# A change to a kernel

A Trainium2 kernel in Tile for eight cores. Each change is traced through the code before it is run; then its result is given, and at the end why.

## The inputs

From the reference program:

~~~python
kernel_name = 'mk_vit_tower_d1_tok_img1024_r4_d8f67f'
~~~

The reference program's inputs, by name, type and shape, before any split over the cores:

~~~text
x: bfloat16 [16, 3, 96, 96]
L0_tok_W: bfloat16 [256, 768]
L0_tok_b: bfloat16 [256]
L0_tok_class_token: bfloat16 [1, 1, 256]
L0_tok_pos_embedding: bfloat16 [1, 37, 256]
L0_attn_w_q: bfloat16 [256, 256]
L0_attn_w_k: bfloat16 [256, 256]
L0_attn_w_v: bfloat16 [256, 256]
L0_attn_w_o: bfloat16 [256, 256]
L0_attn_rel_emb: bfloat16 [65, 16]
L0_ffn_gate_w: bfloat16 [32, 256]
L0_ffn_gate_bias: bfloat16 [32]
L0_ffn_w_gate: bfloat16 [32, 128, 256]
L0_ffn_w_up: bfloat16 [32, 128, 256]
L0_ffn_w_down: bfloat16 [32, 256, 128]
L0_ffn_sh_gate: bfloat16 [256, 256]
L0_ffn_sh_up: bfloat16 [256, 256]
L0_ffn_sh_down: bfloat16 [256, 256]
~~~

## The kernel

This version passes the check below. Lines that stand in the diff are not repeated here, as marked.

~~~python
import numpy as np
import ml_dtypes
from concourse import mybir
import concourse.bass as bass
ALL = ("core_a", "core_b", "hbm")
ACT = mybir.ActivationFunctionType
# ... lines 7 to 12 stand in the diff
T = 74
def input_shard_spec():
    return {
        "x": (ALL, None, None, None),
        "L0_ffn_w_gate": (ALL, None, None),
        "L0_ffn_w_up": (ALL, None, None),
        "L0_ffn_w_down": (ALL, None, None),
    }
def _tables():
    cb = np.zeros((128, 384), np.float32)
    p = np.arange(128)
    cb[:, 0:128] = np.eye(128)
    cb[p, 128 + (p ^ 1)] = 1.0
    cb[p, 256 + p // 16] = 1.0
    t = np.arange(T)
    for j in range(L):
        cb[j, 266 + t] = (t % L == j)
    cb[37, 266 + t] = (t % L >= 1)
    cb[38, 266 + t] = (t % L == 0)
    k = np.arange(L)
    cb[:L, 340:340 + L] = np.where(k[:, None] <= k[None, :], 0.0, -1e30)
    cf = np.zeros((128, 152), np.float32)
    d = p % 16
    inv = (1.0 / np.float32(10000.0) ** (np.arange(0, 16, 2, dtype=np.float32) / 16)).astype(np.float32)
    ang = (t // 2).astype(np.float32)[None, :] * inv[d // 2][:, None]
    cf[:, 0:T] = np.cos(ang)
    cf[:, T:2 * T] = np.sin(ang) * np.where(d % 2 == 0, -1.0, 1.0)[:, None]
    for e in range(2):
        cf[:, 148 + e] = ((p // 16) % 2 == e)
    return cb.astype(ml_dtypes.bfloat16), cf
def kernel(tc, ins, outs):
    nc = tc.nc
    out = outs[0]
    G = [list(range(8))]
# ... lines 47 to 65 stand in the diff
        pb = tile([39, 256], BF, "pb")
# ... lines 67 to 107 stand in the diff
            if ev[0] % 2:
                nc.vector.tensor_copy(out=o, in_=i)
            else:
# ... lines 111 to 384 stand in the diff
            cc.wait_inc(cc.sems[0], inc, acquire=[fin[:]])
        nc.sync.dma_start(out=out.rearrange("(r b) s d -> (b s) r d", b=2), in_=fin[:])
~~~

## The check

Each version is built for the chip and then run in the instruction-level simulator with its race detector on. The run must end, and the outputs must be finite and agree with the reference within bounds. A version can fail by a data race, a semaphore race, a deadlock, NaN or inf, wrong values, a read of memory that it has not written, or a refusal by the build. The simulator fills memory that was never written with NaN and refuses most reads of bytes that still belong to an earlier tile. Tile gives a tile its slot at its first write; tiles of one tag take their slots in the order in which the code first writes them, while other ready work may be reordered; a deadlock over slots is found when the kernel is built. The race detector takes semaphore waits and drains, with what follows from them, as order. Queue order serves between TensorE's matmuls and transposes, except in the row-tile case below; on another engine it does not order a compute instruction's write after an earlier compute instruction's read, whatever the distance. It also counts as data races, when nothing orders them, two engines on one PSUM bank and 32-partition quadrant, reads included; two matmuls from different row tiles of one tiling mode into one bank and quadrant; and two Pool instructions in which different Q7 cores both read or both write the same 16 partitions, the cores being counted from each operand's start partition. A wait on an engine's compute instruction covers its earlier compute instructions. Most reads of SBUF or PSUM bytes last written under another tensor's name are refused, padding included.

## Change 1, to the kernel above

~~~diff
--- before.py
+++ after.py
@@ -7,6 +7,7 @@
 OP = mybir.AluOpType
 AX = mybir.AxisListType
 BF = mybir.dt.bfloat16
+HF = mybir.dt.float16
 F32 = mybir.dt.float32
 RANGES = [(0, 12), (12, 12), (24, 13)]
 L = 37
@@ -47,19 +48,23 @@
     cb_np, cf_np = _tables()
     cb_d = nc.inline_tensor(cb_np)
     cf_d = nc.inline_tensor(cf_np)
-    with tc.sbuf_pool(name="sb", bufs=1) as sb:
+    with tc.sbuf_pool(name="sb", bufs=1) as sb, tc.psum_pool(name="ps", bufs=1) as ps:
         def tile(shape, dt, name):
             return sb.tile(shape, dt, name=name)
-        xr = tile([128, 2, L, 16], BF, "xr")
-        nc.gpsimd.memset(xr[:], 0.0)
+        def bank(tag, bufs=1):
+            return ps.tile([128, 512], F32, name=tag, bufs=bufs)
+        wn = tile([128, 2, 768], BF, "wn")
+        nc.sync.dma_start(out=wn[:], in_=ins["L0_tok_W"].rearrange("(a p) k -> p a k", p=128))
         cb = tile([128, 384], BF, "cb")
         nc.scalar.dma_start(out=cb[:], in_=cb_d[:])
-        wn = tile([128, 2, 768], BF, "wn")
-        nc.sync.dma_start(out=wn[:], in_=ins["L0_tok_W"].rearrange("(a p) k -> p a k", p=128))
+        eps = tile([T, 1], F32, "eps")
+        xr = tile([128, 2, L, 16], BF, "xr")
+        nc.vector.memset(xr[:, :, 0, :], 0.0)
+        nc.vector.memset(xr[32:64, :, 1:L, 0:8].bitcast(F32), 0.0)
         x = ins["x"]
-        for b in range(2):
-            for c in range(3):
-                eng = nc.sync if (3 * b + c) % 2 == 0 else nc.scalar
+        for c in range(3):
+            for b in range(2):
+                eng = nc.sync if b == 0 else nc.scalar
                 eng.dma_start(
                     out=xr[16 * c:16 * c + 16, b, 1:L, :].rearrange("p (g n) w -> p g (n w)", g=6),
                     in_=x[b, c].rearrange("(g p) w -> p g w", p=16))
@@ -67,41 +72,46 @@
         nc.gpsimd.dma_start(out=pb[0:37, :], in_=ins["L0_tok_pos_embedding"][0])
         nc.gpsimd.dma_start(out=pb[37:38, :], in_=ins["L0_tok_b"].rearrange("(a d) -> a d", a=1))
         nc.gpsimd.dma_start(out=pb[38:39, :], in_=ins["L0_tok_class_token"][0])
+        qn = {}
+        for i, w in enumerate("qkvo"):
+            qn[w] = tile([128, 2, 256], BF, "w%sn" % w)
+        for w, eng in zip("qkv", (nc.sync, nc.sync, nc.scalar)):
+            eng.dma_start(out=qn[w][:], in_=ins["L0_attn_w_" + w].rearrange("(a p) k -> p a k", p=128))
+        egn = tile([128, 4, 256], BF, "egn")
+        eun = tile([128, 4, 256], BF, "eun")
+        edn = tile([128, 4, 2, 128], BF, "edn")
+        nc.sync.dma_start(out=egn[:], in_=ins["L0_ffn_w_gate"].rearrange("e i h -> i e h"))
+        nc.sync.dma_start(out=eun[:], in_=ins["L0_ffn_w_up"].rearrange("e i h -> i e h"))
+        nc.sync.dma_start(out=edn[:], in_=ins["L0_ffn_w_down"].rearrange("e (a p) i -> p e a i", p=128))
         relx = tile([73, 16], BF, "relx")
         nc.gpsimd.memset(relx[:], 0.0)
         rel = ins["L0_attn_rel_emb"]
         nc.gpsimd.dma_start(out=relx[0:4, :], in_=rel[0:1, :].to_broadcast([4, 16]))
         nc.gpsimd.dma_start(out=relx[4:69, :], in_=rel[:, :])
-        qn = {}
-        for i, w in enumerate("qkvo"):
-            qn[w] = tile([128, 2, 256], BF, "w%sn" % w)
-            (nc.sync if i % 2 == 0 else nc.scalar).dma_start(
-                out=qn[w][:], in_=ins["L0_attn_w_" + w].rearrange("(a p) k -> p a k", p=128))
         cf = tile([128, 152], F32, "cf")
-        nc.scalar.dma_start(out=cf[:], in_=cf_d[:])
+        nc.gpsimd.dma_start(out=cf[:], in_=cf_d[:])
+        nc.sync.dma_start(out=qn["o"][:], in_=ins["L0_attn_w_o"].rearrange("(a p) k -> p a k", p=128))
         gwn = tile([32, 256], BF, "gwn")
         nc.sync.dma_start(out=gwn[:], in_=ins["L0_ffn_gate_w"][:, :])
         gbias = tile([T, 32], BF, "gbias")
-        nc.scalar.dma_start(out=gbias[:], in_=ins["L0_ffn_gate_bias"].rearrange("(a e) -> a e", a=1).to_broadcast([T, 32]))
-        egn = tile([128, 4, 256], BF, "egn")
-        eun = tile([128, 4, 256], BF, "eun")
-        edn = tile([128, 4, 2, 128], BF, "edn")
-        nc.sync.dma_start(out=egn[:], in_=ins["L0_ffn_w_gate"].rearrange("e i h -> i e h"))
-        nc.scalar.dma_start(out=eun[:], in_=ins["L0_ffn_w_up"].rearrange("e i h -> i e h"))
-        nc.sync.dma_start(out=edn[:], in_=ins["L0_ffn_w_down"].rearrange("e (a p) i -> p e a i", p=128))
+        nc.sync.dma_start(out=gbias[:], in_=ins["L0_ffn_gate_bias"].rearrange("(a e) -> a e", a=1).to_broadcast([T, 32]))
         sgn = tile([128, 2, 256], BF, "sgn")
         sun = tile([128, 2, 256], BF, "sun")
         sdn = tile([128, 2, 256], BF, "sdn")
-        nc.scalar.dma_start(out=sgn[:], in_=ins["L0_ffn_sh_gate"].rearrange("(a p) k -> p a k", p=128))
+        nc.sync.dma_start(out=sgn[:], in_=ins["L0_ffn_sh_gate"].rearrange("(a p) k -> p a k", p=128))
         nc.sync.dma_start(out=sun[:], in_=ins["L0_ffn_sh_up"].rearrange("(a p) k -> p a k", p=128))
-        nc.scalar.dma_start(out=sdn[:], in_=ins["L0_ffn_sh_down"].rearrange("(a p) k -> p a k", p=128))
+        nc.sync.dma_start(out=sdn[:], in_=ins["L0_ffn_sh_down"].rearrange("(a p) k -> p a k", p=128))
+        dummy = tile([1, 2], F32, "dummy")
+        nc.gpsimd.memset(dummy[:], 0.0)
+        nc.scalar.activation(dummy[:, 0:1], dummy[:, 1:2], ACT.Exp)
         ident = cb[:, 0:128]
-        eps = tile([T, 1], F32, "eps")
-        nc.vector.memset(eps[:], 1e-5)
-        ones = tile([37, 32], BF, "ones")
-        nc.vector.memset(ones[:], 1.0)
+        mhalf = tile([T, 1], F32, "mhalf")
+        nc.gpsimd.memset(mhalf[:], -0.5)
+        ones = tile([37, 2], HF, "ones")
+        nc.gpsimd.memset(ones[:], 1.0)
         sbf = tile([37, 1280], BF, "sbf")
         nc.gpsimd.memset(sbf[:, 1184:1280], 0.0)
+        identh = tile([128, 128], HF, "identh")
         ev = [0]
         def evac(o, i):
             ev[0] += 1
@@ -111,274 +121,284 @@
                 nc.scalar.copy(o, i)
         def mm(o, l, r, s, e):
             nc.tensor.matmul(o, lhsT=l, rhs=r, start=s, stop=e, skip_group_check=True)
-        with tc.psum_pool(name="psA", bufs=1) as ps:
-            wT = tile([112, 8, 256], BF, "wT")
-            for b in range(2):
-                nc.vector.tensor_copy(out=xr[64:112, b, :, 0:8], in_=xr[0:48, b, :, 8:16])
-            for jp in range(4):
-                pt = ps.tile([128, 512], F32, name="pt", bufs=3)
-                nc.vector.memset(pt[32:64, :], 0.0)
-                for s in range(2):
-                    for jj in range(2):
-                        for a in range(2):
-                            j = 8 * s + 2 * jp + jj
-                            mm(pt[64 * s:64 * s + 48, jj * 256 + a * 128:jj * 256 + a * 128 + 128], wn[:, a, j::16], ident, jj + a == 0, jj + a == 2)
-                evac(wT[:, 2 * jp:2 * jp + 2, :].rearrange("p a d -> p (a d)"), pt[0:112, :])
-            ph = ps.tile([T, 256], F32, name="ph")
-            mm(ph[:], cb[0:39, 266:340], pb[:], True, False)
-            for j in range(8):
-                mm(ph[:], xr[0:112, :, :, j].rearrange("p b n -> p (b n)"), wT[:, j, :], False, j == 7)
-            h = tile([T, 256], F32, "h")
-            nc.scalar.copy(h[:], ph[:])
-            def layernorm(src, nm):
-                st = tile([T, 6], F32, nm + "st")
-                mv = tile([T, 2], F32, nm + "mv")
-                rs = tile([T, 1], F32, nm + "rs")
-                hn = tile([T, 256], BF, nm + "hn")
-                nc.vector.bn_stats(out=st[:], in_=src)
-                nc.vector.bn_aggr(out=mv[:], in_=st[:])
-                ln = tile([T, 1], F32, nm + "ln")
-                nc.scalar.activation(ln[:], mv[:, 1:2], ACT.Ln, bias=eps[:])
-                nc.scalar.activation(rs[:], ln[:], ACT.Exp, scale=-0.5)
-                nc.vector.tensor_scalar(out=hn[:], in0=src, scalar1=mv[:, 0:1], scalar2=rs[:], op0=OP.subtract, op1=OP.mult)
-                return hn
-            def transposed(hn, nm, pool):
-                pt = pool.tile([128, 512], F32, name="pt", bufs=3)
-                for a in range(2):
-                    mm(pt[:, a * T:(a + 1) * T], hn[:, a * 128:(a + 1) * 128], ident[0:T, 0:T], a == 0, a == 1)
-                hT = tile([128, 2, T], BF, nm)
-                nc.vector.tensor_copy(out=hT[:].rearrange("p a (q b) -> p a b q", b=2), in_=pt[:, 0:2 * T].rearrange("p (a b q) -> p a b q", a=2, b=2))
-                return hT
-            qkT = {}
-            for w in "qk":
-                qkT[w] = tile([128, 2, 2, 2, 128], BF, "w%sT" % w)
+        def layernorm(src, nm):
+            st = tile([T, 6], F32, nm + "st")
+            mv = tile([T, 2], F32, nm + "mv")
+            ve = tile([T, 1], F32, nm + "ve")
+            rs = tile([T, 1], F32, nm + "rs")
+            hn = tile([T, 256], HF, nm + "hn")
+            nc.vector.bn_stats(out=st[:], in_=src)
+            nc.vector.bn_aggr(out=mv[:], in_=st[:])
+            nc.vector.tensor_scalar(out=ve[:], in0=mv[:, 1:2], scalar1=1e-5, scalar2=None, op0=OP.add)
+            nc.gpsimd.tensor_tensor(out=rs[:], in0=ve[:], in1=mhalf[:], op=OP.pow)
+            nc.vector.tensor_scalar(out=hn[:], in0=src, scalar1=mv[:, 0:1], scalar2=rs[:], op0=OP.subtract, op1=OP.mult)
+            return hn
+        wT = tile([112, 8, 256], BF, "wT")
+        pts = []
+        for jp in range(4):
+            pt = bank("pt", 3) if jp < 3 else bank("E")
+            nc.vector.memset(pt[32:64, :], 0.0)
+            pts.append(pt)
+        nc.vector.tensor_copy(out=identh[:], in_=ident)
+        for jp in range(4):
+            pt = pts[jp]
+            for s in range(2):
+                for jj in range(2):
+                    for a in range(2):
+                        j = 8 * s + 2 * jp + jj
+                        mm(pt[64 * s:64 * s + 48, jj * 256 + a * 128:jj * 256 + a * 128 + 128], wn[:, a, j::16], ident, jj + a == 0, jj + a == 2)
+            evac(wT[:, 2 * jp:2 * jp + 2, :].rearrange("p a d -> p (a d)"), pt[0:112, :])
+        for b in range(2):
+            nc.vector.tensor_copy(out=xr[64:112, b, :, 0:8], in_=xr[0:48, b, :, 8:16])
+        phb = bank("A")
+        ph = phb[0:T, 0:256]
+        mm(ph, cb[0:39, 266:340], pb[:], True, False)
+        for j in range(8):
+            mm(ph, xr[0:112, :, :, j].rearrange("p b n -> p (b n)"), wT[:, j, :], False, j == 7)
+        hn = layernorm(ph, "l1")
+        h = tile([T, 256], F32, "h")
+        nc.scalar.copy(h[:], ph)
+        hT = tile([128, 2, T], HF, "hT")
+        pt = bank("A")
+        for a in range(2):
+            mm(pt[:, a * T:(a + 1) * T], hn[:, a * 128:(a + 1) * 128], identh[0:T, 0:T], a == 0, a == 1)
+        nc.vector.tensor_copy(out=hT[:].rearrange("p a (q b) -> p a b q", b=2), in_=pt[:, 0:2 * T].rearrange("p (a b q) -> p a b q", a=2, b=2))
+        qkT = {}
+        for w in "qk":
+            qkT[w] = tile([128, 2, 2, 2, 128], HF, "w%sT" % w)
+            for cc in range(2):
+                pt = bank("pt", 3)
+                for hf in range(2):
+                    mm(pt[:, hf * 256:(hf + 1) * 256], qn[w][:, hf, cc * 128:(cc + 1) * 128], cb[:, 0:256], hf == 0, hf == 1)
+                o = qkT[w][:, cc].rearrange("p a b d -> p (a b d)")
+                if w == "q":
+                    nc.scalar.mul(o, pt[:], 0.25)
+                else:
+                    evac(o, pt[:])
+        wvT = tile([128, 2, 256], HF, "wvT")
+        pt = bank("pt", 3)
+        for cc in range(2):
+            for a in range(2):
+                mm(pt[:, cc * 256 + a * 128:cc * 256 + a * 128 + 128], qn["v"][:, a, cc * 128:(cc + 1) * 128], ident, cc + a == 0, cc + a == 2)
+        evac(wvT[:].rearrange("p a d -> p (a d)"), pt[:])
+        pA, pB, pv = bank("B"), bank("C"), bank("D")
+        for v, pq in enumerate((pA, pB)):
+            for i, (w, hf) in enumerate((("q", 0), ("q", 1), ("k", 0), ("k", 1))):
                 for cc in range(2):
-                    pt = ps.tile([128, 512], F32, name="pt", bufs=3)
-                    for hf in range(2):
-                        mm(pt[:, hf * 256:(hf + 1) * 256], qn[w][:, hf, cc * 128:(cc + 1) * 128], cb[:, 0:256], hf == 0, hf == 1)
-                    o = qkT[w][:, cc].rearrange("p a b d -> p (a b d)")
-                    if w == "q":
-                        nc.scalar.mul(o, pt[:], 0.25)
-                    else:
-                        evac(o, pt[:])
-            wvT = tile([128, 2, 256], BF, "wvT")
-            pt = ps.tile([128, 512], F32, name="pt", bufs=3)
+                    mm(pq[:, i * T:(i + 1) * T], qkT[w][:, cc, hf, v, :], hT[:, cc, :], i + cc == 0, i == 3 and cc == 1)
+        for b in range(2):
             for cc in range(2):
-                for a in range(2):
-                    mm(pt[:, cc * 256 + a * 128:cc * 256 + a * 128 + 128], qn["v"][:, a, cc * 128:(cc + 1) * 128], ident, cc + a == 0, cc + a == 2)
-            evac(wvT[:].rearrange("p a d -> p (a d)"), pt[:])
-            woM = tile([128, 2, 2, 256], BF, "woM")
-            pt = ps.tile([128, 512], F32, name="pt", bufs=3)
-            for hf in range(2):
-                for a in range(2):
-                    mm(pt[:, hf * 256 + a * 128:hf * 256 + a * 128 + 128], qn["o"][:, a, hf * 128:(hf + 1) * 128], ident, hf + a == 0, hf + a == 2)
-            for e in range(2):
-                nc.vector.tensor_scalar(out=woM[:, :, e, :], in0=pt[:].rearrange("p (a d) -> p a d", a=2), scalar1=cf[:, 148 + e:149 + e], scalar2=None, op0=OP.mult)
-            relT = tile([128, 73], BF, "relT")
-            pr = ps.tile([128, 512], F32, name="pt", bufs=3)
-            relx8 = tile([73, 8, 16], BF, "relx8")
-            nc.vector.tensor_copy(out=relx8[:], in_=relx[:, :].unsqueeze(1).to_broadcast([73, 8, 16]))
-            mm(pr[:, 0:73], relx8[:].rearrange("p a d -> p (a d)"), ident[0:73, 0:73], True, True)
-            evac(relT[:], pr[:, 0:73])
-            RT = tile([37, L, 32], BF, "RT")
-            for q0 in range(0, L, 16):
-                n = min(16, L - q0)
-                pr = ps.tile([128, 512], F32, name="pt", bufs=3)
-                for q in range(q0, q0 + n):
-                    mm(pr[0:37, (q - q0) * 32:(q - q0 + 1) * 32], ident[0:73, 36 - q:73 - q], relx[:, :].unsqueeze(1).to_broadcast([73, 2, 16]), q == q0, q == q0 + n - 1)
-                evac(RT[:, q0:q0 + n, :].rearrange("p a d -> p (a d)"), pr[0:37, 0:n * 32])
-            gwT = tile([128, 2, 32], BF, "gwT")
-            pr = ps.tile([128, 512], F32, name="pt", bufs=3)
-            for a in range(2):
-                mm(pr[:, a * 32:(a + 1) * 32], gwn[:, a * 128:(a + 1) * 128], ident[0:32, 0:32], a == 0, a == 1)
-            evac(gwT[:].rearrange("p a d -> p (a d)"), pr[:, 0:64])
-            hn = layernorm(ph[:], "l1")
-            hT = transposed(hn, "hT1", ps)
-            pA = ps.tile([128, 4, T], F32, name="pA")
-            pB = ps.tile([128, 4, T], F32, name="pB")
-            for v, pq in enumerate((pA, pB)):
-                for i, (w, hf) in enumerate((("q", 0), ("q", 1), ("k", 0), ("k", 1))):
-                    for cc in range(2):
-                        mm(pq[:, i, :], qkT[w][:, cc, hf, v, :], hT[:, cc, :], i + cc == 0, i == 3 and cc == 1)
-            pv = ps.tile([37, 2, 256], F32, name="pv")
-            for b in range(2):
-                for cc in range(2):
-                    mm(pv[:, b, :], hT[:, cc, b::2], wvT[:, cc, :], b + cc == 0, b + cc == 2)
-            V = tile([37, 2, 256], BF, "V")
-            nc.scalar.copy(V[:], pv[:])
-            t1 = tile([128, 4, T], F32, "t1")
-            t2 = tile([128, 4, T], F32, "t2")
-            qk = tile([128, 4, T], BF, "qk")
-            nc.vector.tensor_tensor(out=t1[:], in0=pA[:], in1=cf[:, 0:T].unsqueeze(1).to_broadcast([128, 4, T]), op=OP.mult)
-            nc.vector.tensor_tensor(out=t2[:], in0=pB[:], in1=cf[:, T:2 * T].unsqueeze(1).to_broadcast([128, 4, T]), op=OP.mult)
-            nc.vector.tensor_tensor(out=qk[:], in0=t1[:], in1=t2[:], op=OP.add)
-            QBD = tile([128, L, 2, 8, 2], BF, "QBD")
-            for hf in range(2):
-                nc.vector.tensor_tensor(
-                    out=QBD[:, :, hf], in0=qk[:, hf, :].rearrange("p (q b) -> p q b", b=2).unsqueeze(2).to_broadcast([128, L, 8, 2]),
-                    in1=cb[:, 256:264].unsqueeze(1).unsqueeze(3).to_broadcast([128, L, 8, 2]), op=OP.mult)
-        with tc.psum_pool(name="psB", bufs=1) as ps:
-            S = []
-            for r, (q0, n) in enumerate(RANGES):
-                s = ps.tile([37, 13, 32], F32, name="S%d" % r)
-                S.append(s)
-                mm(s[:, 0:n, :], ident[0:37, 0:37], cb[0:37, 340 + q0:340 + q0 + n].unsqueeze(2).to_broadcast([37, n, 32]), True, False)
-            for r, (q0, n) in enumerate(RANGES):
-                for q in range(q0, q0 + n):
-                    mm(S[r][:, q - q0, :], relT[:, 36 - q:73 - q], QBD[:, q].rearrange("p a c b -> p (a c b)"), False, False)
-                for b in range(2):
-                    for hf in range(2):
-                        mm(S[r][:, 0:n, :].rearrange("p q (a c b) -> p q a c b", a=2, b=2)[:, :, hf, :, b],
-                           qk[:, 2 + hf, b::2], QBD[:, q0:q0 + n, hf, :, b], False, False)
-                o = sbf[:, q0 * 32:(q0 + n) * 32]
-                i = S[r][:, 0:n, :].rearrange("p q c -> p (q c)")
-                if r == 1:
-                    nc.scalar.copy(o, i)
-                else:
-                    nc.vector.tensor_copy(out=o, in_=i)
-            tt = ps.tile([128, 10, 38], BF, name="tt")
-            for c in range(10):
-                nc.tensor.transpose(tt[:, c, 0:37], sbf[:, c * 128:(c + 1) * 128], ident[0:37, 0:37])
-            negm = tile([128, 10], BF, "negm")
-            nc.vector.tensor_reduce(out=negm[:], in_=tt[:, :, 0:37], axis=AX.X, op=OP.max, negate=True)
-            AT = tile([37, L, 32], BF, "AT")
-            for r, (q0, n) in enumerate(RANGES):
-                for c in range(q0 // 4, (q0 + n + 3) // 4):
-                    m = min(4, L - 4 * c)
-                    mm(S[r][:, 4 * c - q0:4 * c - q0 + m, :].rearrange("p q c -> p (q c)"),
-                       negm[:, c:c + 1].to_broadcast([128, 37]), ident[:, 0:32 * m], False, 4 * c + m == q0 + n)
-                nc.scalar.activation(AT[:, q0:q0 + n, :], S[r][:, 0:n, :], ACT.Exp)
-            dummy = tile([1, 1], F32, "dummy")
-            nc.scalar.activation(dummy[:], AT[0:1, L - 1, 0:1], ACT.Silu)
-            pc = ps.tile([128, L, 8], F32, name="pc")
-            pn = ps.tile([128, L, 8], F32, name="pn")
-            ATv = AT[:].rearrange("k q (a c) -> k q a c", a=2)
-            for q in range(L):
-                for g in range(4):
-                    mm(pc[32 * g:32 * g + 32, q, :].rearrange("p (a c) -> p a c", a=2), RT[:, q, :], ATv[:, q, :, 4 * g:4 * g + 4], q == 0, False)
-            for g in range(4):
-                mm(pn[32 * g:32 * g + 32, :, :].rearrange("p q (a c) -> p q a c", a=2), ones[:], ATv[:, :, :, 4 * g:4 * g + 4], True, True)
-            for b in range(2):
-                for hf in range(2):
-                    for g in range(4):
-                        mm(pc[32 * g:32 * g + 32, :, :].rearrange("p q (a e b) -> p q a e b", a=2, b=2)[:, :, hf, :, b],
-                           V[:, b, hf * 128 + 32 * g: hf * 128 + 32 * g + 32],
-                           AT[:].rearrange("k q (a g e b) -> k q a g e b", a=2, g=4, b=2)[:, :, hf, g, :, b], False, b == 1 and hf == 1)
-            rinv = tile([128, L, 8], F32, "rinv")
-            nc.vector.reciprocal(out=rinv[:], in_=pn[:])
-            cn = tile([128, 4, 2, L], BF, "cn")
-            nc.vector.tensor_tensor(out=cn[:].rearrange("p c b q -> p q c b"), in0=pc[:].rearrange("p q (c b) -> p q c b", b=2),
-                                    in1=rinv[:].rearrange("p q (c b) -> p q c b", b=2), op=OP.mult)
-            po = ps.tile([T, 256], F32, name="po")
-            for hf in range(2):
-                for e in range(2):
-                    mm(po[:], cn[:, 2 * hf + e].rearrange("p b q -> p (b q)"), woM[:, hf, e, :], hf + e == 0, hf + e == 2)
-            h2 = tile([T, 256], F32, "h2")
-            nc.vector.tensor_tensor(out=h2[:], in0=po[:], in1=h[:], op=OP.add)
-        pay = tile([128, 4, 768], BF, "pay")
-        shg = tile([128, 2, 256], BF, "shg")
-        shu = tile([128, 2, 256], BF, "shu")
-        shd = tile([128, 2, 256], BF, "shd")
-        recv = [tile([128, 8, 768], BF, "recv%d" % j) for j in range(4)]
-        with tc.psum_pool(name="psW", bufs=1) as ps:
-            for e in range(4):
-                pt = ps.tile([128, 768], F32, name="pw", bufs=1)
-                for hc in range(2):
-                    mm(pt[:, hc * 128:hc * 128 + 128], egn[:, e, hc * 128:hc * 128 + 128], ident, hc == 0, False)
-                    mm(pt[:, 256 + hc * 128:256 + hc * 128 + 128], eun[:, e, hc * 128:hc * 128 + 128], ident, False, hc == 1)
-                for hc in range(2):
-                    mm(pt[:, 512 + hc * 128:512 + hc * 128 + 128], edn[:, e, hc, :], ident, hc == 0, hc == 1)
-                evac(pay[:, e, 0:512], pt[:, 0:512])
-                evac(pay[:, e, 512:768], pt[:, 512:768])
-            for src, dst in ((sgn, shg), (sun, shu), (sdn, shd)):
-                pt = ps.tile([128, 512], F32, name="pw2", bufs=1)
-                for cc in range(2):
-                    for a in range(2):
-                        mm(pt[:, cc * 256 + a * 128:cc * 256 + a * 128 + 128], src[:, a, cc * 128:(cc + 1) * 128], ident, cc + a == 0, cc + a == 2)
-                evac(dst[:].rearrange("p a d -> p (a d)"), pt[:])
+                mm(pv[0:37, b * 256:(b + 1) * 256], hT[:, cc, b::2], wvT[:, cc, :], b + cc == 0, b + cc == 2)
+        t1 = tile([128, 4, T], F32, "t1")
+        t2 = tile([128, 4, T], F32, "t2")
+        qk = tile([128, 4, T], HF, "qk")
+        pAv = pA[:, 0:4 * T].rearrange("p (i t) -> p i t", i=4)
+        pBv = pB[:, 0:4 * T].rearrange("p (i t) -> p i t", i=4)
+        nc.vector.tensor_tensor(out=t1[:], in0=pAv, in1=cf[:, 0:T].unsqueeze(1).to_broadcast([128, 4, T]), op=OP.mult)
+        nc.vector.tensor_tensor(out=t2[:], in0=pBv, in1=cf[:, T:2 * T].unsqueeze(1).to_broadcast([128, 4, T]), op=OP.mult)
+        nc.vector.tensor_tensor(out=qk[:], in0=t1[:], in1=t2[:], op=OP.add)
+        QBD = tile([128, L, 2, 8, 2], HF, "QBD")
+        for hf in range(2):
+            nc.vector.tensor_tensor(
+                out=QBD[:, :, hf], in0=qk[:, hf, :].rearrange("p (q b) -> p q b", b=2).unsqueeze(2).to_broadcast([128, L, 8, 2]),
+                in1=cb[:, 256:264].unsqueeze(1).unsqueeze(3).to_broadcast([128, L, 8, 2]), op=OP.mult)
+        V = tile([37, 2, 256], HF, "V")
+        nc.scalar.copy(V[:].rearrange("p b d -> p (b d)"), pv[0:37, :])
+        relT = tile([128, 73], HF, "relT")
+        pr = bank("pt", 3)
+        relx8 = tile([73, 8, 16], BF, "relx8")
+        nc.gpsimd.tensor_copy(out=relx8[:], in_=relx[:, :].unsqueeze(1).to_broadcast([73, 8, 16]))
+        mm(pr[:, 0:73], relx8[:].rearrange("p a d -> p (a d)"), ident[0:73, 0:73], True, True)
+        evac(relT[:], pr[:, 0:73])
+        pay = tile([128, 4, 768], HF, "pay")
+        recv = [tile([128, 8, 768], HF, "recv%d" % j) for j in range(4)]
+        for e in range(4):
+            pt = bank("pt", 3)
+            for hc in range(2):
+                mm(pt[:, hc * 128:hc * 128 + 128], egn[:, e, hc * 128:hc * 128 + 128], ident, hc == 0, False)
+                mm(pt[:, 256 + hc * 128:256 + hc * 128 + 128], eun[:, e, hc * 128:hc * 128 + 128], ident, False, hc == 1)
+            nc.vector.tensor_copy(out=pay[:, e, 0:512], in_=pt[:])
+            pt = bank("pt", 3)
+            for hc in range(2):
+                mm(pt[:, hc * 128:hc * 128 + 128], edn[:, e, hc, :], ident, hc == 0, hc == 1)
+            nc.scalar.copy(pay[:, e, 512:768], pt[:, 0:256])
         with tc.collective(replica_groups=G, shared_outs=[r[:] for r in recv], sems=4) as cc:
             incs = []
             for j in range(4):
                 incs.append(cc.remote_dma_broadcast_einops(recv[j][:], pay[:, j, :], remote_sem=cc.sems[j], repeat="R p f -> S p R f"))
             for j in range(4):
                 cc.wait_inc(cc.sems[j], incs[j], acquire=[recv[j][:]])
-        with tc.psum_pool(name="psC", bufs=1) as ps:
-            hn2 = layernorm(h2[:], "l2")
-            pt = ps.tile([128, 2, T], F32, name="small", bufs=1)
+        S = []
+        for r, (q0, n) in enumerate(RANGES):
+            s = bank("BCD"[r])[0:37, 0:n * 32].rearrange("p (q c) -> p q c", c=32)
+            S.append(s)
+            mm(s, ident[0:37, 0:37], cb[0:37, 340 + q0:340 + q0 + n].unsqueeze(2).to_broadcast([37, n, 32]), True, False)
+            for q in range(q0, q0 + n):
+                mm(s[:, q - q0, :], relT[:, 36 - q:73 - q], QBD[:, q].rearrange("p a c b -> p (a c b)"), False, False)
+            for b in range(2):
+                for hf in range(2):
+                    mm(s.rearrange("p q (a c b) -> p q a c b", a=2, b=2)[:, :, hf, :, b],
+                       qk[:, 2 + hf, b::2], QBD[:, q0:q0 + n, hf, :, b], False, False)
+            o = sbf[:, q0 * 32:(q0 + n) * 32]
+            i = s.rearrange("p q c -> p (q c)")
+            if r == 1:
+                nc.scalar.copy(o, i)
+            else:
+                nc.vector.tensor_copy(out=o, in_=i)
+        tt = bank("A")
+        negm = tile([128, 10], BF, "negm")
+        AT = tile([37, 40, 32], HF, "AT")
+        nc.gpsimd.memset(AT[:, 37:40, :], 1.0)
+        for r, (q0, n) in enumerate(RANGES):
+            c0, c1 = q0 // 4, (q0 + n + 3) // 4
+            for c in range(c0, c1):
+                mm(tt[:, c * 37:(c + 1) * 37], sbf[:, c * 128:(c + 1) * 128], ident[0:37, 0:37], c == 0, False)
+            nc.vector.tensor_reduce(out=negm[:, c0:c1], in_=tt[:, c0 * 37:c1 * 37].rearrange("p (c k) -> p c k", k=37), axis=AX.X, op=OP.max, negate=True)
+            for c in range(c0, c1):
+                m = min(4, L - 4 * c)
+                mm(S[r][:, 4 * c - q0:4 * c - q0 + m, :].rearrange("p q c -> p (q c)"),
+                   negm[:, c:c + 1].to_broadcast([128, 37]), ident[:, 0:32 * m], False, 4 * c + m == q0 + n)
+            nc.scalar.activation(AT[:, q0:q0 + n, :], S[r], ACT.Exp)
+        nc.scalar.activation(dummy[:, 0:1], AT[0:1, L - 1, 0:1], ACT.Silu)
+        RT = tile([37, L, 32], HF, "RT")
+        for q0 in range(0, L, 16):
+            n = min(16, L - q0)
+            pr = bank("pt", 3)
+            for q in range(q0, q0 + n):
+                mm(pr[0:37, (q - q0) * 32:(q - q0 + 1) * 32], ident[0:73, 36 - q:73 - q], relx[:, :].unsqueeze(1).to_broadcast([73, 2, 16]), q == q0, q == q0 + n - 1)
+            evac(RT[:, q0:q0 + n, :].rearrange("p a d -> p (a d)"), pr[0:37, 0:n * 32])
+        woM = tile([128, 2, 2, 256], HF, "woM")
+        pt = bank("pt", 3)
+        for hf in range(2):
             for a in range(2):
-                mm(pt[:, a, :], hn2[:, a * 128:(a + 1) * 128], ident[0:T, 0:T], a == 0, a == 1)
-            hT2 = tile([128, 2, T], BF, "hT2")
-            nc.vector.tensor_copy(out=hT2[:], in_=pt[:])
-            pl = ps.tile([128, 2, T], F32, name="small", bufs=1)
-            plv = pl[0:T, 0, 0:32]
+                mm(pt[:, hf * 256 + a * 128:hf * 256 + a * 128 + 128], qn["o"][:, a, hf * 128:(hf + 1) * 128], ident, hf + a == 0, hf + a == 2)
+        for e in range(2):
+            nc.vector.tensor_scalar(out=woM[:, :, e, :], in0=pt[:].rearrange("p (a d) -> p a d", a=2), scalar1=cf[:, 148 + e:149 + e], scalar2=None, op0=OP.mult)
+        pc = bank("E")[:, 0:L * 8].rearrange("p (q c) -> p q c", c=8)
+        pn = bank("pt", 3)[:, 0:320].rearrange("p (q c) -> p q c", c=8)
+        psum_s = bank("pt", 3)
+        ATv = AT[:].rearrange("k q (a c) -> k q a c", a=2)
+        for c in range(10):
+            mm(psum_s[:, c:c + 1], AT[:, 4 * c:4 * c + 4, :].rearrange("k q c -> k (q c)"), ones[:, 0:1], c == 0, c == 9)
+        rinvh = tile([128, 10], HF, "rinvh")
+        with nc.allow_low_precision("softmax denominators lie in [1, 37]"):
+            nc.vector.reciprocal(out=rinvh[:], in_=psum_s[:, 0:10])
+        for q in range(L):
+            for g in range(4):
+                mm(pc[32 * g:32 * g + 32, q, :].rearrange("p (a c) -> p a c", a=2), RT[:, q, :], ATv[:, q, :, 4 * g:4 * g + 4], q == 0, False)
+        for b in range(2):
+            for hf in range(2):
+                for g in range(4):
+                    mm(pc[32 * g:32 * g + 32, :, :].rearrange("p q (a e b) -> p q a e b", a=2, b=2)[:, :, hf, :, b],
+                       V[:, b, hf * 128 + 32 * g: hf * 128 + 32 * g + 32],
+                       AT[:, 0:L].rearrange("k q (a g e b) -> k q a g e b", a=2, g=4, b=2)[:, :, hf, g, :, b], False, b == 1 and hf == 1)
+        idv = identh[:].rearrange("p (q a c) -> p q a c", q=4, a=2)
+        for c in range(10):
+            for g in range(4):
+                mm(pn[32 * g:32 * g + 32, 4 * c:4 * c + 4, :].rearrange("p q (a c) -> p q a c", a=2),
+                   rinvh[:, c:c + 1].to_broadcast([128, 32]), idv[:, :, :, 4 * g:4 * g + 4], c == 0, c == 9)
+        pns = tile([128, L, 8], F32, "pns")
+        nc.scalar.copy(pns[:], pn[:, 0:L, :])
+        cn = tile([128, 4, 2, L], HF, "cn")
+        nc.vector.tensor_tensor(out=cn[:].rearrange("p c b q -> p q c b"), in0=pc.rearrange("p q (c b) -> p q c b", b=2),
+                                in1=pns[:].rearrange("p q (c b) -> p q c b", b=2), op=OP.mult)
+        po = bank("A")[0:T, 0:256]
+        for hf in range(2):
+            for e in range(2):
+                mm(po, cn[:, 2 * hf + e].rearrange("p b q -> p (b q)"), woM[:, hf, e, :], hf + e == 0, hf + e == 2)
+        h2 = tile([T, 256], F32, "h2")
+        nc.vector.tensor_tensor(out=h2[:], in0=po, in1=h[:], op=OP.add)
+        hn2 = layernorm(h2[:], "l2")
+        pt = bank("A")
+        for a in range(2):
+            mm(pt[:, a * T:(a + 1) * T], hn2[:, a * 128:(a + 1) * 128], identh[0:T, 0:T], a == 0, a == 1)
+        hT2 = tile([128, 2, T], HF, "hT2")
+        nc.vector.tensor_copy(out=hT2[:].rearrange("p a t -> p (a t)"), in_=pt[:, 0:2 * T])
+        gwT = tile([128, 2, 32], HF, "gwT")
+        pr = bank("pt", 3)
+        for a in range(2):
+            mm(pr[:, a * 32:(a + 1) * 32], gwn[:, a * 128:(a + 1) * 128], ident[0:32, 0:32], a == 0, a == 1)
+        evac(gwT[:].rearrange("p a d -> p (a d)"), pr[:, 0:64])
+        shg = tile([128, 2, 256], HF, "shg")
+        shu = tile([128, 2, 256], HF, "shu")
+        shd = tile([128, 2, 256], HF, "shd")
+        for src, dst in ((sgn, shg), (sun, shu), (sdn, shd)):
+            pt = bank("pt", 3)
             for cc in range(2):
-                mm(plv, hT2[:, cc, :], gwT[:, cc, :], cc == 0, cc == 1)
-            sc0 = tile([T, 32], F32, "sc0")
-            nc.scalar.activation(sc0[:], plv, ACT.Tanh, scale=0.5)
-            sc = tile([T, 32], F32, "sc")
-            nc.vector.tensor_scalar(out=sc[:], in0=sc0[:], scalar1=0.5, scalar2=0.5, op0=OP.mult, op1=OP.add)
-            scb = tile([T, 8, 4], F32, "scb")
-            scbf = scb[:].rearrange("t g e -> t (g e)")
-            nc.vector.tensor_tensor(out=scbf, in0=sc[:], in1=gbias[:], op=OP.add)
-            pr = tile([T, 8, 6], F32, "pr")
-            nc.vector.tensor_tensor(out=pr[:, :, 0:3], in0=scb[:, :, 0:3], in1=scb[:, :, 1:4], op=OP.add)
-            nc.vector.tensor_tensor(out=pr[:, :, 3:5], in0=scb[:, :, 0:2], in1=scb[:, :, 2:4], op=OP.add)
-            nc.vector.tensor_tensor(out=pr[:, :, 5:6], in0=scb[:, :, 0:1], in1=scb[:, :, 3:4], op=OP.add)
-            gs = tile([T, 8], F32, "gs")
-            nc.vector.tensor_reduce(out=gs[:], in_=pr[:], axis=AX.X, op=OP.max)
-            g8 = tile([T, 8], F32, "g8")
-            nc.vector.max(out=g8[:], in_=gs[:])
-            nc.vector.memset(g8[:, 4:8], 3.0e38)
-            gr = tile([T, 8], F32, "gr")
-            nc.vector.match_replace(out=gr[:], in_to_replace=g8[:], in_values=gs[:], imm_value=-1.0e30)
-            msk = tile([T, 8, 4], F32, "msk")
-            mskf = msk[:].rearrange("t g e -> t (g e)")
-            nc.vector.scalar_tensor_tensor(out=msk[:], in0=gr[:].unsqueeze(2).to_broadcast([T, 8, 4]), scalar=-1.0e30, in1=scb[:], op0=OP.is_equal, op1=OP.mult)
-            m8 = tile([T, 8], F32, "m8")
-            nc.vector.max(out=m8[:], in_=mskf)
-            mr = tile([T, 32], F32, "mr")
-            nc.vector.match_replace(out=mr[:], in_to_replace=m8[:], in_values=mskf, imm_value=-1.0e30)
-            wsel = tile([T, 32], F32, "wsel")
-            wsum = tile([T, 1], F32, "wsum")
-            nc.vector.scalar_tensor_tensor(out=wsel[:], in0=mr[:], scalar=-1.0e30, in1=sc[:], op0=OP.is_equal, op1=OP.mult, accum_out=wsum[:])
-            wr = tile([T, 1], F32, "wr")
-            nc.vector.tensor_scalar(out=wr[:], in0=wsum[:], scalar1=1e-20, scalar2=None, op0=OP.add)
-            nc.vector.reciprocal(out=wr[:], in_=wr[:])
-            comb = tile([T, 32], BF, "comb")
-            nc.vector.tensor_scalar(out=comb[:], in0=wsel[:], scalar1=wr[:], scalar2=2.5, op0=OP.mult, op1=OP.mult)
-            py = ps.tile([T, 256], F32, name="py")
-            def unit(u):
-                if u < 2:
-                    return ([shg[:, cc, u * 128:(u + 1) * 128] for cc in range(2)], [shu[:, cc, u * 128:(u + 1) * 128] for cc in range(2)], shd[:, u, :], None)
-                j, R = divmod(u - 2, 8)
-                w = recv[j]
-                return ([w[:, R, cc * 128:cc * 128 + 128] for cc in range(2)], [w[:, R, 256 + cc * 128:384 + cc * 128] for cc in range(2)], w[:, R, 512:768], 4 * R + j)
-            groups = [(0, 2)] + [(2 + 4 * i, 4) for i in range(8)]
-            for u0, n in groups:
-                pg = ps.tile([128, 4, T], F32, name="pg", bufs=2)
-                pu = ps.tile([128, 4, T], F32, name="pu", bufs=2)
-                us = [unit(u) for u in range(u0, u0 + n)]
+                for a in range(2):
+                    mm(pt[:, cc * 256 + a * 128:cc * 256 + a * 128 + 128], src[:, a, cc * 128:(cc + 1) * 128], ident, cc + a == 0, cc + a == 2)
+            evac(dst[:].rearrange("p a d -> p (a d)"), pt[:])
+        plv = bank("pt", 3)[0:T, 0:32]
+        for cc in range(2):
+            mm(plv, hT2[:, cc, :], gwT[:, cc, :], cc == 0, cc == 1)
+        sc0 = tile([T, 32], F32, "sc0")
+        nc.scalar.activation(sc0[:], plv, ACT.Tanh, scale=0.5)
+        sc = tile([T, 32], F32, "sc")
+        nc.vector.tensor_scalar(out=sc[:], in0=sc0[:], scalar1=0.5, scalar2=0.5, op0=OP.mult, op1=OP.add)
+        scb = tile([T, 8, 4], F32, "scb")
+        scbf = scb[:].rearrange("t g e -> t (g e)")
+        nc.vector.tensor_tensor(out=scbf, in0=sc[:], in1=gbias[:], op=OP.add)
+        pr = tile([T, 8, 6], F32, "pr")
+        nc.vector.tensor_tensor(out=pr[:, :, 0:3], in0=scb[:, :, 0:3], in1=scb[:, :, 1:4], op=OP.add)
+        nc.vector.tensor_tensor(out=pr[:, :, 3:5], in0=scb[:, :, 0:2], in1=scb[:, :, 2:4], op=OP.add)
+        nc.vector.tensor_tensor(out=pr[:, :, 5:6], in0=scb[:, :, 0:1], in1=scb[:, :, 3:4], op=OP.add)
+        gs = tile([T, 8], F32, "gs")
+        nc.vector.tensor_reduce(out=gs[:], in_=pr[:], axis=AX.X, op=OP.max)
+        g8 = tile([T, 8], F32, "g8")
+        nc.vector.max(out=g8[:], in_=gs[:])
+        nc.vector.memset(g8[:, 4:8], 3.0e38)
+        gr = tile([T, 8], F32, "gr")
+        nc.vector.match_replace(out=gr[:], in_to_replace=g8[:], in_values=gs[:], imm_value=-1.0e30)
+        msk = tile([T, 8, 4], F32, "msk")
+        mskf = msk[:].rearrange("t g e -> t (g e)")
+        nc.vector.scalar_tensor_tensor(out=msk[:], in0=gr[:].unsqueeze(2).to_broadcast([T, 8, 4]), scalar=-1.0e30, in1=scb[:], op0=OP.is_equal, op1=OP.mult)
+        m8 = tile([T, 8], F32, "m8")
+        nc.vector.max(out=m8[:], in_=mskf)
+        mr = tile([T, 32], F32, "mr")
+        nc.vector.match_replace(out=mr[:], in_to_replace=m8[:], in_values=mskf, imm_value=-1.0e30)
+        wsel = tile([T, 32], F32, "wsel")
+        wsum = tile([T, 1], F32, "wsum")
+        nc.vector.scalar_tensor_tensor(out=wsel[:], in0=mr[:], scalar=-1.0e30, in1=sc[:], op0=OP.is_equal, op1=OP.mult, accum_out=wsum[:])
+        wr = tile([T, 1], F32, "wr")
+        nc.vector.tensor_scalar(out=wr[:], in0=wsum[:], scalar1=1e-20, scalar2=None, op0=OP.add)
+        nc.vector.reciprocal(out=wr[:], in_=wr[:])
+        comb = tile([T, 32], HF, "comb")
+        nc.vector.tensor_scalar(out=comb[:], in0=wsel[:], scalar1=wr[:], scalar2=2.5, op0=OP.mult, op1=OP.mult)
+        py = bank("A")[0:T, 0:256]
+        def unit(u):
+            if u < 2:
+                return ([shg[:, cc, u * 128:(u + 1) * 128] for cc in range(2)], [shu[:, cc, u * 128:(u + 1) * 128] for cc in range(2)], shd[:, u, :], None)
+            j, R = divmod(u - 2, 8)
+            w = recv[j]
+            return ([w[:, R, cc * 128:cc * 128 + 128] for cc in range(2)], [w[:, R, 256 + cc * 128:384 + cc * 128] for cc in range(2)], w[:, R, 512:768], 4 * R + j)
+        groups = [(0, 2)] + [(2 + 4 * i, 4) for i in range(8)]
+        for gi, (u0, n) in enumerate(groups):
+            pg = bank("BC"[gi % 2])
+            pu = bank("DE"[gi % 2])
+            us = [unit(u) for u in range(u0, u0 + n)]
+            for i, (wg, wu, wd, e) in enumerate(us):
+                for cc in range(2):
+                    mm(pg[:, i * T:(i + 1) * T], wg[cc], hT2[:, cc, :], i + cc == 0, i == n - 1 and cc == 1)
+            for i, (wg, wu, wd, e) in enumerate(us):
+                for cc in range(2):
+                    mm(pu[:, i * T:(i + 1) * T], wu[cc], hT2[:, cc, :], i + cc == 0, i == n - 1 and cc == 1)
+            sg = sb.tile([128, 4 * T], HF, name="sg", bufs=3)
+            nc.scalar.activation(sg[:, 0:n * T], pg[:, 0:n * T], ACT.Silu)
+            a = sb.tile([128, 4 * T], HF, name="act", bufs=9)
+            nc.vector.tensor_tensor(out=a[:, 0:n * T], in0=sg[:, 0:n * T], in1=pu[:, 0:n * T], op=OP.mult)
+            if us[0][3] is not None:
+                pcb = bank("pt", 3)
                 for i, (wg, wu, wd, e) in enumerate(us):
-                    for cc in range(2):
-                        mm(pg[:, i, :], wg[cc], hT2[:, cc, :], i + cc == 0, i == n - 1 and cc == 1)
-                for i, (wg, wu, wd, e) in enumerate(us):
-                    for cc in range(2):
-                        mm(pu[:, i, :], wu[cc], hT2[:, cc, :], i + cc == 0, i == n - 1 and cc == 1)
-                sg = sb.tile([128, 4, T], BF, name="sg", bufs=3)
-                nc.scalar.activation(sg[:, 0:n, :], pg[:, 0:n, :], ACT.Silu)
-                a = sb.tile([128, 4, T], BF, name="act", bufs=3)
-                nc.vector.tensor_tensor(out=a[:, 0:n, :], in0=sg[:, 0:n, :], in1=pu[:, 0:n, :], op=OP.mult)
-                if us[0][3] is not None:
-                    pcb = ps.tile([128, 4, T], F32, name="pcb", bufs=2)
-                    for i, (wg, wu, wd, e) in enumerate(us):
-                        mm(pcb[:, i, :], comb[:, e:e + 1].to_broadcast([T, 128]), ident[0:T, 0:T], i == 0, i == n - 1)
-                    a2 = sb.tile([128, 4, T], BF, name="act2", bufs=3)
-                    nc.vector.tensor_tensor(out=a2[:], in0=a[:], in1=pcb[:], op=OP.mult)
-                    a = a2
-                for i, (wg, wu, wd, e) in enumerate(us):
-                    mm(py[:], a[:, i, :], wd, u0 + i == 0, u0 + i == 33)
-            y = tile([T, 256], BF, "y")
-            nc.vector.tensor_tensor(out=y[:], in0=py[:], in1=h2[:], op=OP.add)
+                    mm(pcb[:, i * T:(i + 1) * T], comb[:, e:e + 1].to_broadcast([T, 128]), identh[0:T, 0:T], i == 0, i == n - 1)
+                cs = sb.tile([128, 4 * T], HF, name="cs", bufs=3)
+                nc.scalar.copy(cs[:], pcb[:, 0:4 * T])
+                a2 = sb.tile([128, 4 * T], HF, name="act2", bufs=3)
+                nc.vector.tensor_tensor(out=a2[:], in0=a[:], in1=cs[:], op=OP.mult)
+                a = a2
+            for i, (wg, wu, wd, e) in enumerate(us):
+                mm(py, a[:, i * T:(i + 1) * T], wd, u0 + i == 0, u0 + i == 33)
+        y = tile([T, 256], BF, "y")
+        nc.vector.tensor_tensor(out=y[:], in0=py, in1=h2[:], op=OP.add)
         fin = tile([T, 8, 256], BF, "fin")
         with tc.collective(replica_groups=G, shared_outs=[fin[:]], sems=1) as cc:
             inc = cc.remote_dma_broadcast_einops(fin[:], y[:], remote_sem=cc.sems[0], repeat="R p f -> S p R f")
~~~

### Trace

1. Hunks in diff order.
   - `HF` is added.
   - One PSUM pool replaces psA, psB, psW and psC. `bank` gives [128,512] F32 tiles under tags pt×3 and A to E.
   - `xr` gets two Vector memsets instead of a whole one; its loads swap loop order.
   - Weight loads change order and queues; `cf` moves to Pool's queue.
   - `eps` loses its memset; `mhalf`, `identh`, a wider `dummy` and a smaller `ones` arrive.
   - The layernorm uses Pool `pow`.
   - Most intermediates become fp16.
   - The weight exchange moves ahead of the scores.
   - `tt` comes from matmuls; `AT` grows to 40 rows; denominators go through `psum_s`, `rinvh`, `pn`, `pns`.
   - The expert loop uses tags B/C and D/E, and adds `cs`.

2. PSUM space: [128,512] F32 is 2048 bytes per partition, one bank. Three for pt plus A, B, C, D, E make 8, which is the whole of PSUM as the Trainium skill's PSUM page sizes it. It fits with nothing over.

3. Is some byte of `xr` read unwritten? The matmul reads `xr[0:112, :, :, j]`, j 0 to 7.
   - Partitions 0–47, n 1..36, come from the loads (c=0: 0–15, c=2: 32–47).
   - n=0 comes from `xr[:, :, 0, :]`.
   - Partitions 48–63, n≥1, columns 0–7 come from `xr[32:64, :, 1:L, 0:8].bitcast(F32)`. Eight bf16 become four fp32, and offset 16 elements is 32 bytes, so it is aligned.
   - Partitions 64–111 come from the copy of `xr[0:48, b, :, 8:16]`, whose n=0 is zeroed and whose rest is loaded.
   
   Partitions 32–47 are written by memset and load alike; both are tile writes that Tile orders. Every read byte has a writer.

4. `pt[32:64]` is zeroed, then s=0 writes partitions 0–47 with M=48. `first_mm` clears bits and not data, so rows 48–63 keep zero and `pt[0:112]` is defined. s=1 begins in quadrants 2 and 3 with its own start. For jp=3 the tile is E, used later only by `pc`. Sound.

5. `eps` is still created, but does any read of it remain? `layernorm` now adds 1e-5 as an immediate into `ve`; no `bias=eps[:]` survives. A tile with neither write nor read takes no slot under the stated rule.

6. Is Pool `pow` legal here? `ve`, `mhalf` and `rs` are [74,1] F32 SBUF tiles, so no PSUM operand reaches Pool. `mhalf` is written by memset earlier. The result is (var+eps)^-0.5, the earlier value. The Trainium skill does not say whether Pool takes this op, so some risk stays.

7. Matmul dtypes pair by pair: hn·identh, qkT·hT, hT·wvT, relT·QBD, qk·QBD, RT·AT, V·AT, AT·ones, rinvh·identh, cn·woM, hT2·gwT, recv·hT2, comb·identh, act·recv are fp16 on both sides. cb·pb, xr·wT, sbf·ident, negm·ident, relx8·ident and the weight transposes are bf16 on both sides. No pair mixes them. The mask value -1e30 stays in bf16 `cb`/`sbf` and F32 PSUM; fp16 sees it only after Exp, as 0.

8. Score banks: S0, S1, S2 take B, C, D after `pA`, `pB`, `pv`. Their last readers (t1, t2, the `V` copy) stand earlier in the code, so no release depends on a later S write. Ranges r=0: c 0–2; r=1: c 3–5; r=2: c 6–9, m=1 at c=9. `tt` uses columns 37c, ending at 370. Only c=0 starts; later columns find their bits clear and overwrite. Does the reduction of columns 0–110 collide with PE writing 111 on? The pages give Tile's same-bank serialisation within a tensor, so this is ordered. Column c=9 reads `sbf[:,1152:1280]`, with 1184 on zeroed by Pool.

9. Denominators. `AT` rows 37–39 hold 1.0, so c=9 sums defined data; those columns give 37. For each c, lhsT is [37,128] and rhs [37,1], filling `psum_s[:, c]`. `rinvh` is [128,10] and positive, since each column's maximum contributes about 1. The fp16 reciprocal is inside `allow_low_precision`.

   For `pn`, lhsT is `rinvh[:, c]` broadcast to 32 columns, and rhs is 4×2×4=32 identity columns at 4g. Row block g thus receives the inverses for heads 4g..4g+3, in the order that `pc` uses. At c=0 each g starts its own quadrant; c=1..9 overwrite cleared columns. q runs to 39, so `pn[:, 0:L, :]` is written.

   In `cn` only `pc` is in PSUM, because `pns` is SBUF; the one-PSUM-input rule of the Trainium skill's PSUM page is kept.

10. Could pt slots cycle? `pn` is created before `psum_s` but is written after it, and the slot comes at the first write. Order: RT ×3, woM, psum_s, pn. RT and woM evacuate independently; `psum_s` needs one slot, `pn` another, and `pn` waits only on `rinvh`. Three slots suffice. Afterwards gwT, three shared weights, plv and each `pcb` release through one copy or activation. Nothing held asks for a further pt slot.

11. Tag A: ph, hT's pt, tt, po, hn2's pt, py. Is ph read after the second A tile's first write? `h` copies ph before that line, and `hn` reads it before the transpose. po is freed by `h2`, the next pt by `hT2`; py then stays to the end. E: pts[3], pc, then `pu` at gi=1, after `cn`. No cycle.

12. Exchange: `pay[:, e, 0:512]` and `512:768` are both written before each broadcast. All four sends precede the waits on every core, with one semaphore per j. If the waits hold some engine, nothing any peer's send needs stands behind them: pay depends on loads and PE work earlier in the code. `recv` tiles have unique names and one buffer.

13. Expert loop: gi=0, n=2 uses 148 columns and reads only `a[:, 0:148]`. gi=1 has u 2–5, gi=8 u 30–33, n=4, full 296, so `a[:]` and `cs[:]` are fully written. `py` starts at u=0 and stops at 33. Tags B and D are reused at gi=2 after the gi=0 activation and multiply have read them.

14. `dummy` is zeroed before Exp reads element 1. `identh` is copied from `cb` before the first transpose. `relx8` on Pool and the other Pool operands start at partition 0, so the Q7 cores match. SBUF growth is a few KiB in a total dominated by `recv` (49152 bytes) and far below the limit.

15. Weighing: no race, cycle or unwritten read follows from the printed lines. The riskiest new access is the partial zeroing of `xr`, closed by `xr[32:64, :, 1:L, 0:8].bitcast(F32)` for partitions 48–63. What doubt remains is builder acceptance of Pool `pow` and of an untouched `eps`, plus fp16 rounding, which is finer than bf16. The forecast is a pass.

Verdict before the run: it passes the check (chance of passing: 80 in 100).

### Result

The version passed the check.

## Why change 1 passed

A near version produced NaN or inf:

~~~text
concourse.bass_interp.WorkerFailure: Worker process crashed during simulation: 1 (exit code 1), 2 (exit code 1), 3 (exit code 1), 4 (exit code 1), 5 (exit code 1), 6 (exit code 1), 7 (exit code 1), 8 (exit code 1)
Worker 1 raised bass_rust.NonfiniteError: the PE array's copy of I-714's weights has 3072 nonfinite elements, 75%
(The other workers' errors are in this exception's `raised`, and on stderr.)
~~~

From that version to this one:

~~~diff
--- before.py
+++ after.py
@@ -249,5 +249,5 @@
         negm = tile([128, 10], BF, "negm")
         AT = tile([37, 40, 32], HF, "AT")
-        nc.gpsimd.memset(AT[:, 37:40, :], 0.0)
+        nc.gpsimd.memset(AT[:, 37:40, :], 1.0)
         for r, (q0, n) in enumerate(RANGES):
             c0, c1 = q0 // 4, (q0 + n + 3) // 4
@@ -281,9 +281,7 @@
         for c in range(10):
             mm(psum_s[:, c:c + 1], AT[:, 4 * c:4 * c + 4, :].rearrange("k q c -> k (q c)"), ones[:, 0:1], c == 0, c == 9)
-        rinv = tile([128, 10], F32, "rinv")
         rinvh = tile([128, 10], HF, "rinvh")
-        nc.vector.tensor_scalar(out=rinv[:], in0=psum_s[:, 0:10], scalar1=1e-6, scalar2=None, op0=OP.max)
         with nc.allow_low_precision("softmax denominators lie in [1, 37]"):
-            nc.vector.reciprocal(out=rinvh[:], in_=rinv[:])
+            nc.vector.reciprocal(out=rinvh[:], in_=psum_s[:, 0:10])
         for q in range(L):
             for g in range(4):
~~~

The easiest place to break is the tail of the softmax denominators. `AT` has 40 rows but only L = 37 queries, and `psum_s` column c=9 covers q 36 to 39, so its partitions 32 to 127 come entirely from padding. `nc.gpsimd.memset(AT[:, 37:40, :], 1.0)` makes each padded sum 37 ones = 37, so the reciprocal stored in fp16 `rinvh` is about 0.027.

The near version zeroed those rows. The sums were then 0, its `scalar1=1e-6` with `OP.max` raised them to 1e-6, and the reciprocal 1e6 exceeds fp16's largest finite value, 65504, so it became inf. `rinvh[:, c:c + 1].to_broadcast([128, 32])` is the weight operand. At c=9, 96 of 128 partitions are inf, and 96 × 32 = 3072 of 4096 is 75%: exactly the message's count, which makes I-714 likely one of those `pn` matmuls.

Zero entries of `idv` would not hide this: inf times 0 is NaN, so the real query 36 in the same matmul would be spoiled too (not run beyond the error).

The deciding rule is fp16's range applied to the code's own numbers; the message confirms it, and no skill page is needed.

On a chip. No chip run of this version is shown, and a pass in the simulator leaves that open.

The trace in hindsight. Step 9 decided it: padded rows hold 1.0, their sums are 37, and `rinvh` is positive. It did not spell out the fp16 overflow that a zero sum brings.

Step 4 is false in "used later only by `pc`": tag E is also taken by `pu = bank("DE"[gi % 2])` at odd gi, as step 11 lists. The slot order still holds.

Step 9 misnames the heads: `4 * g:4 * g + 4` picks four of the 16 (head, batch) columns of each half, so block g holds heads 2g and 2g+1 of each half for both batches, not heads 4g..4g+3. The layout still matches `pc`, which takes the same columns.

Step 12 left open whether the waits hold an engine. By default `wait_inc` only declares a count and executes nothing; later accesses to the acquired `recv` wait.

The pass settles the open doubts on Pool `pow` and the untouched `eps` for the build and simulator. Step 15 named the `xr` zeroing as riskiest; the near version's run points to the `AT` padding.

To carry over. When a softmax denominator is padded and its reciprocal is stored in fp16 as a matmul operand, work out the padded sum and its reciprocal against fp16's range: a small clamp such as 1e-6 still overflows, and an inf also spoils real columns that share the contraction.
